# A change to a kernel

A Trainium2 kernel in raw Bass. Each change is traced through the code before it is run; then its result is given, and at the end why.

## The kernel

This version passes the check below. Parts that the changes do not touch are left out, as marked.

~~~python
import itertools
from contextlib import ExitStack
import concourse.bass as bass
from concourse import mybir
ALU = mybir.AluOpType
ACT = mybir.ActivationFunctionType
AXX = mybir.AxisListType.X
F32 = mybir.dt.float32
F32R = mybir.dt.float32r
BF16 = mybir.dt.bfloat16
I32 = mybir.dt.int32
U32 = mybir.dt.uint32
ds = bass.ds
P = 128
LN_EPS = 1e-5
CAPACITY_FACTOR = 1.25
TOP_K = 2
GN = 8
GROUPS = P // GN
# ... lines 20 to 24 left out
SG = GROUPS // STEPS
SC = SG * CPG
PAIR = 2
HALF = 64
BOTH = HALF + ROWS
# ... lines 30 to 35 left out
GCH = 35
GFIRST, GCYCLE = (5,), 4
RING = 9
# ... lines 39 to 43 left out
def gnn_ffn_kernel(nc, a, out, E):
    x, src, dst, pairs = a["x"], a["src"], a["dst"], a["pairs"]
    N, D = out.shape
    NX, _, F = a["W1"].shape
    T = -(-N // P)
    REST = N - (T - 1) * P
    KD, KF = D // P, F // P
# ... lines 51 to 68 left out
    GT = 3
    NG = (T - 1) // GT
    HELD, FIRST, SQUARED, FIX_FROM, EARLY = 24, 12, 22, 22, 16
    FIX_ENDS = [min(HELD, max(0, t + 1 - FIX_FROM)) for t in range(T)]
    ROOT_AT, KEY_AT = 13, 7
    SPLIT = HELD + 3
    HOT_AT, COUNT_AT = SPLIT + 1, SPLIT + 6
# ... lines 76 to 84 stand in the diff
    ND, NGATH, ITEMS = len(DENSE), len(GATHERED), GCH + 1
    NP = (ND + 1) // 2
    def even_runs(cols):
        at = 0
        while at < len(cols):
# ... lines 90 to 94 left out
    def picks(cols, every):
        for r in range(every):
            for at, n, col, step in even_runs(cols[r::every]):
                first = r + at * every
# ... lines 99 to 104 left out
    LAST = (ND - 1) % 2
    assert DENSE[ND - 3:] == [T - 3, T - 2, T - 1] and NGATH % len(GFIRST) == 0 and ROWS <= HALF
    def items(i, s):
        lo = FROM
# ... lines 109 to 116 left out
        m, lo, hi = items(i, s)
# ... lines 118 to 126 left out
    with ExitStack() as ctx:
        def sb(name, shape, dt=F32):
            return ctx.enter_context(nc.sbuf_tensor(name, shape, dt))
        def sem(name):
            return ctx.enter_context(nc.semaphore(name))
        x_parts = [(0, 4), (4, 12), (12, 24), (24, 36), (36, T)]
        ident = sb("ident", [P, P])
# ... lines 134 to 138 left out
        ones = sb("ones", [P, P])
# ... lines 140 to 175 left out
        scale = sb("scale", [P, T])
# ... lines 177 to 180 left out
        rstd = sb("rstd", [P, T])
        shift = sb("shift", [P, T])
# ... lines 183 to 189 left out
        route = sb("route", [1, 12, NX])
        route_ix = sb("route_ix", [1, 8], U32)
        zmean = sb("zmean", [P, KD])
# ... lines 193 to 205 stand in the diff
            def take(name, shape, dt=F32):
                size = 2 if dt == BF16 else WORD
                for n in shape[1:]:
                    size *= n
                t = nc.alloc_sbuf_tensor_at(name, shape, dt, offset=place_at[0])
                place_at[0] += -(-size // 64) * 64
# ... lines 212 to 222 stand in the diff
        total = room("total", [T, BOTH])
        cut = room("cut", [BOTH, NCUT, T])
# ... lines 225 to 228 left out
        block_key = room("block_key", [BOTH, NP])
        turned_x = room("turned_x", [P, 2, D])
# ... lines 231 to 245 stand in the diff
        fall = room("fall", [P, 1])
        iota_wide = room("iota_wide", [P, KEYS])
# ... lines 248 to 255 left out
        low_i = room("low_i", [P, COLS], I32)
        high_i = room("high_i", [P, COLS], I32)
# ... lines 258 to 264 stand in the diff
        hit = room("hit", [P, T, NRANGE])
        cand = room("cand", [P, T, NRANGE])
# ... lines 267 to 271 left out
        block_node = room("block_node", [P, T])
        table = room("table", [1, 3, T], I32)
# ... lines 274 to 289 stand in the diff
        b2w = room("b2w", [P, D])
        stf = room("stf", [P, GT, 6])
# ... lines 292 to 298 left out
        adj_ps, acc, zsum, rt_ps = banks[0:SG], banks[4:6], banks[6], banks[7]
# ... lines 300 to 304 left out
        zt_ps, h1_ps, y_ps = banks[0:2], banks[2:6], banks[6:8]
# ... lines 306 to 355 left out
        row_used = sem("row_used")
# ... lines 357 to 367 left out
        acc_ready = sem("acc_ready")
# ... lines 369 to 389 left out
        slot_free = sem("slot_free")
        zsum_ready = sem("zsum_ready")
# ... lines 392 to 398 stand in the diff
        x1b_first = sem("x1b_first")
        w2_in = [sem(f"w2_in{k}") for k in range(TOP_K)]
        w_split = sem("w_split")
        x1_in = [sem(f"x1_in{k}") for k in range(2)]
        shift_ready = sem("shift_ready")
        z_made = sem("z_made")
        prep = sem("prep")
        z_turned = sem("z_turned")
        zh_kept = sem("zh_kept")
        zl_kept = sem("zl_kept")
        h1_made = sem("h1_made")
        g_made = sem("g_made")
        gl_made = sem("gl_made")
# ... lines 412 to 419 left out
        N_WEIGHTS = 16 * 4
        N_LATE = 16 * 3
# ... lines 422 to 428 stand in the diff
        def hold(eng, semaphore, value):
            eng.wait_ge(semaphore, value)
            if not isinstance(value, int):
                eng.sem_inc(held, 1)
# ... lines 433 to 436 left out
        def sums_free(eng, d):
            eng.wait_ge(epi, d * EPI + (2 * EPI + 2))
# ... lines 439 to 446 left out
        def tab_made(eng):
            eng.wait_ge(lo_made, T - HELD)
            eng.wait_ge(lo_fixed, HELD)
        def is_dense(eng):
            eng.wait_ge(flag_ready, 1)
            return eng.value_load(flag[0:1, 0:1], min_val=0, max_val=EDGES + CPG * T * ROWS + T) == 0
        def by_runs(eng):
            eng.wait_ge(runs_flag_ready, 1)
            return eng.value_load(runs_flag[0:1, 0:1], min_val=0, max_val=EDGES + P * SEGS) == 0
        def block_edges(eng, d):
            return (eng.value_load(table[0:1, 0, ds(d, 1)], min_val=0, max_val=EDGES),
                    eng.value_load(table[0:1, 1, ds(d, 1)], min_val=1, max_val=MAXB),
# ... lines 459 to 470 stand in the diff
        def _(sp):
            sp.sem_inc(res_free, 2)
            sp.dma_start(dst_all[:, 0:COLS], dst[0:EDGES].rearrange("(p c) -> p c", p=P)).then_inc(edges_in, 16)
            with nc.allow_non_contiguous_dma(reason="the edge after each partition's last, once"):
# ... lines 475 to 486 left out
            def load_list(m):
                at = sp.value_load(list_starts[0:1, m:m + 1], min_val=0, max_val=2 * EDGES)
                sp.dma_start(lists[:, m % 2, :, :], pairs.rearrange("e s -> (e s)")[ds(at, 2 * P * GCH)].rearrange("(p c s) -> p c s", c=GCH, s=2)).then_inc(list_in[m % 2], 16)
            with sp.If(is_dense(sp)):
# ... lines 491 to 502 left out
                for d in range(T):
# ... lines 504 to 507 left out
                    if d in GATHERED[:NGATH - 2]:
                        m = GATHERED.index(d)
                        sp.wait_ge(row_used, (m + 1) * GCH)
                        load_list(m + 2)
                    if d == GATHERED[-1]:
                        sp.wait_ge(row_used, NGATH * GCH)
# ... lines 514 to 518 left out
            with sp.Else():
# ... lines 520 to 524 left out
                with sp.Fori(0, T) as d:
                    start, n, first = block_edges(sp, d)
                    with sp.Fori(0, n) as j:
                        b = first + j
                        at = nc.s_assert_within(start + j * BATCH, 0, EDGES, skip_runtime_bounds_check_because="a block's last batch starts before its last edge")
                        def edges(t, lo, hi):
                            return t[ds(at, BATCH)].rearrange("(p u) -> p u", u=U)[:, lo:hi]
                        for h, (lo, hi) in enumerate(PARTS):
                            sp.wait_ge(slot_free, b * U + hi)
                            sp.dma_start(src_ix[h][:, :], edges(src, lo, hi)).then_inc(src_in[h], 16)
# ... lines 535 to 543 stand in the diff
            def stored(kk, times):
                hold(sp, res_stored[kk], times * 16)
# ... lines 546 to 558 left out
        def _(pool):
            g = nc.gpsimd
            pool.sem_inc(x1_out, 2)
            pool.sem_inc(prep, 2 * PREP)
# ... lines 563 to 587 left out
            for i, node in enumerate(CUTS):
                cols = below[:, i, :].rearrange("p (j g) -> p j g", g=GROUPS)
                g.affine_select(out=cols, in_=cols, compare_op=ALU.is_gt, fill=0.0, base=node,
                                pattern=[[0, 2 * HALF // GROUPS], [GN, GROUPS]], channel_multiplier=-1).then_inc(consts, 1)
            def load_tile(d, k):
                g.dma_start(xin[:, k, :], x[ds(d * P, P), :]).then_inc(tile_in[k], 16)
# ... lines 594 to 596 left out
            def store_x1(d, k):
                hold(pool, epi, d * EPI + (2 * EPI + 5))
                g.dma_start(x1_dram[ds(d * P, P), :], x1[:, k, :]).then_inc(x1_stored[k], 16)
# ... lines 600 to 605 stand in the diff
            with pool.If(is_dense(pool)):
# ... lines 607 to 615 left out
                def gather(n):
# ... lines 617 to 621 left out
                    if n >= RING:
                        pool.wait_ge(row_used, n - RING + 1)
# ... lines 624 to 627 left out
                def ends(i):
# ... lines 629 to 635 left out
                    if i == FROM - 2:
                        for n in range(RING):
                            gather(n)
                pool.wait_ge(starts_ready, N_STARTS)
                for q in range(3):
# ... lines 641 to 651 stand in the diff
                    g.iota(buf[:, :], pattern, base=0, channel_multiplier=m, allow_small_or_imprecise_dtypes=True).then_inc(g_consts, 1)
                pool.wait_ge(table_ready, 1)
                pool.wait_ge(h_stored, 16)
                def gathers(d):
                    load_tile(d, 0)
                    _, n, first = block_edges(pool, d)
# ... lines 658 to 669 left out
                with pool.Fori(0, T) as d:
# ... lines 671 to 686 stand in the diff
            def powers(gr):
# ... lines 688 to 699 left out
        def _(dve):
# ... lines 701 to 711 left out
            dve.sem_inc(zl_kept, KD)
# ... lines 713 to 768 left out
            with dve.If(by_runs(dve)):
                for c in range(RSTEPS):
                    k, cols = c % 2, slice(c * SC, (c + 1) * SC)
# ... lines 772 to 932 left out
            with dve.If(is_dense(dve)):
# ... lines 934 to 1007 left out
                between = {}
# ... lines 1009 to 1029 left out
            with dve.Else():
# ... lines 1031 to 1079 left out
                def gathered_block(d, nodes):
                    _, n, first = block_edges(dve, d)
                    with dve.Fori(0, n) as j:
# ... lines 1083 to 1085 left out
                        v.tensor_scalar(dst_loc[:, :], dst_ix[:, :], block_node[:, ds(d, 1)], None, ALU.subtract).then_inc(loc_ready, 1)
# ... lines 1087 to 1100 left out
            rs = [0]
            def rstep(ins):
                rs[0] += 1
                ins.then_inc(rt, 1)
            def rsettled():
                dve.wait_ge(rt, rs[0])
            def row(i, n=NX):
# ... lines 1108 to 1113 stand in the diff
            rstep(v.scalar_tensor_tensor(out=row(0), in0=rt_ps[0:1, 0:NX], scalar=-1.0, in1=br[:, :], op0=ALU.mult, op1=ALU.subtract))
# ... lines 1115 to 1120 stand in the diff
            rstep(v.tensor_scalar(row(2), row(10), cell(2), float(N), ALU.mult, ALU.mult))
            rstep(v.tensor_scalar(row(1), row(10), cell(2), None, ALU.mult))
            rsettled()
            rstep(v.reciprocal(row(3), row(2)))
            rsettled()
            rstep(v.tensor_scalar(row(4), row(3), CAP, 1.0, ALU.mult, ALU.min))
            rsettled()
            rstep(v.scalar_tensor_tensor(out=row(5), in0=row(1), scalar=-1.0, in1=row(4), op0=ALU.mult, op1=ALU.mult))
            rsettled()
            rstep(v.tensor_reduce(cell(3), row(5), AXX, ALU.min))
            assert rs[0] == ROUTE_EXP[1]
            dve.wait_ge(rt_act, 2)
            rstep(v.max(row(7), row(6)))
# ... lines 1134 to 1159 stand in the diff
                    v.tensor_tensor(gl[:, k, c, 0:n], gf[:, c % GF, 0:n], gh[:, k, c, 0:n].bitcast(F32), ALU.subtract).then_inc(gl_made, 1)
            def bc(row, n):
                return row[:, :].rearrange("p (o d) -> p o d", o=1).to_broadcast([P, n, D])
            def prepare(g, k, n):
                dve.wait_ge(done, g * (2 * GT) + 2 * GT)
                dve.wait_ge(z_made, g * GT + n)
                v.tensor_tensor(zb[:, k, 0:n, :], zf[:, k, 0:n, :], bc(b2w, n), ALU.add).then_inc(prep, 1)
                v.tensor_tensor(x1b[:, k, 0:n, :], x1f[:, k, 0:n, :], bc(beta_bc, n), ALU.add).then_inc(prep, 1)
            def out_stats(g, k, m):
# ... lines 1169 to 1171 left out
                dve.wait_ge(prep, g * PREP + (2 * PREP + 1))
                dve.wait_ge(done, t * 2 + (2 * GT + 2))
                y = y_ps[(k * GT + m) % 2]
                v.tensor_tensor(pre[:, m, :], y[:, 0:D], zb[:, k, m, :], ALU.add).then_inc(norm, 1)
# ... lines 1176 to 1182 left out
                v.tensor_scalar(vare[:, ds(t, 1)], mvf[:, m, 1:2], LN_EPS, None, ALU.add).then_inc(norm, 1)
            def out_end(g, k, m):
                t = g * GT + m
                v.scalar_tensor_tensor(out=pre[:, m, :], in0=pre[:, m, :], scalar=mvf[:, m, 0:1], in1=gamma_bc[:, :],
                                       op0=ALU.subtract, op1=ALU.mult).then_inc(done, 1)
                dve.wait_ge(pow_ready, t + 1)
                dve.wait_ge(done, t * 2 + (4 * GT + 1))
                dve.wait_ge(prep, g * PREP + (2 * PREP + 2))
# ... lines 1191 to 1193 left out
            def output(g, k, n, between=None):
                out_stats(g, k, 0)
                if between:
                    between()
                for m in range(1, n):
# ... lines 1199 to 1214 stand in the diff
            rsettled()
            rstep(v.scalar_tensor_tensor(out=b2w[:, :], in0=b2e[:, 1, :], scalar=wts[:, 1:2], in1=b2w[:, :],
                                         op0=ALU.mult, op1=ALU.add))
# ... lines 1218 to 1224 stand in the diff
            assert rs[0] == ROUTE_END
            dve.wait_ge(z_made, GT)
            v.tensor_tensor(zb[:, 0, :, :], zf[:, 0, :, :], bc(b2w, GT), ALU.add).then_inc(prep, PREP)
# ... lines 1228 to 1240 left out
        def _(act):
            s = nc.scalar
            act.sem_inc(bank_kept, SG)
            act.sem_inc(zh_kept, KD)
# ... lines 1245 to 1248 left out
            s.activation(unused_rise[:, :], rise[:, :], ACT.Relu, scale=-1.0, accum_out=fall[:, :]).then_inc(fall_made, 1)
# ... lines 1250 to 1268 left out
            def tile_step(t, then=None):
# ... lines 1270 to 1276 left out
                if t == HELD - 2:
                    act.wait_ge(root_in, 2)
                    s.activation(sd1[:, FIRST:T], scale[:, FIRST:T], ACT.Sqrt).then_inc(root_made, 1)
                for i in range(FIX_ENDS[t - 1] if t else 0, FIX_ENDS[t]):
                    fix(i)
                if t == ROOT_AT:
                    act.wait_ge(deg_kept, 1)
                    s.activation(sd[:, :], deg_sb[:, :], ACT.Sqrt, bias=ones[:, 0:1]).then_inc(root_made, 1)
                    act.wait_ge(root_in, 1)
                    s.activation(sd1[:, 0:FIRST], scale[:, 0:FIRST], ACT.Sqrt).then_inc(root_made, 1)
                if t == KEY_AT:
                    act.wait_ge(iota_made, 3)
                    s.copy(iota_key[:, :, :], iota_wide[:, :].rearrange("p (n o) -> p n o", o=1).to_broadcast([P, KEYS, PAIR])).then_inc(key_made, 1)
# ... lines 1290 to 1293 left out
            def last_tiles(between):
                for t in range(SPLIT, T):
                    tile_step(t, between.get(t))
            def deviation(d):
# ... lines 1298 to 1303 stand in the diff
                    s.copy(turned[:, q % 2, :, :].rearrange("p v r -> p (v r)"), edge_ps).then_inc(turned_kept, 1)
                def keep_counts(b, k, s_):
                    for j in range(SG // 2):
                        act.wait_ge(bank_ready, b * (STEPS * SG) + (s_ * SG + 2 * j + 2 + 2 * SG))
                        at = (s_ * SG + 2 * j) * GN
                        s.copy(adj[k][:, :].rearrange("p (q n) -> p q n", n=P)[:, :, at:at + 2 * GN].rearrange("p q (b n) -> p q b n", b=2),
# ... lines 1310 to 1314 left out
                def hot_rows(i, s_):
                    made = chunks(i, s_) if i < ND else []
                    for n in made:
# ... lines 1318 to 1320 left out
                        if n >= RING:
                            act.wait_ge(row_used, n - RING + 1)
                        s.activation(hot_row[:, u, :], iota[:, :], ACT.Square, bias=own_dst[:, c:c + 1]).then_inc(squared, 1)
                    if made:
                        act.wait_ge(squared, made[-1] + 1)
                        first, n = made[0] % RING, len(made)
                        for lo, hi in ((first, min(first + n, RING)), (0, max(first + n - RING, 0))):
                            if hi > lo:
                                hot = hot_row[:, lo:hi, :].rearrange("p u n -> p (u n)")
                                s.activation(hot, hot.bitcast(F32), ACT.Relu, scale=-1.0, bias=ones[:, 0:1]).then_inc(hot_row_made, hi - lo)
# ... lines 1331 to 1345 left out
                keep_first(GROUPS - 1)
                for b in range(1, ND):
# ... lines 1348 to 1374 stand in the diff
                        act.wait_ge(y_made, g * GT + GT)
                    act.wait_ge(h1_made, g * CF + (c + 1))
                    bias = b1e[:, c // KF, c % KF:c % KF + 1]
# ... lines 1378 to 1395 stand in the diff
            gelus(0, 0, GT * P, range(2, CF))
            act.wait_ge(rt, ROUTE_WTS)
            for k in range(TOP_K):
                act.wait_ge(w2_in[k], 16)
                s.activation(W2h[:, k, :, :], W2e[:, k, :, :], ACT.Copy, scale=wts[:, k:k + 1]).then_inc(w_split, 1)
            half = CF // 2
# ... lines 1402 to 1413 left out
        def _(pe):
            mm = nc.tensor.matmul
# ... lines 1416 to 1419 left out
            pe.sem_inc(z_turned, 2)
# ... lines 1421 to 1423 left out
            for q in range(KD):
                last = mm(cum_ps[:, 0:D], ones[:, :], W[:, q, 1:D + 1], start=(q == 0), stop=(q == KD - 1))
            last.then_inc(w_mean, 1)
            def turn_x(t):
# ... lines 1428 to 1432 left out
                for q in range(KD):
                    last = nc.tensor.transpose(turn_ps[t % 2][:, q * P:(q + 1) * P], xs[:, t, q * P:(q + 1) * P], ident[:, :])
                last.then_inc(x_turned, 1)
            def make_h(t):
# ... lines 1437 to 1441 left out
                for q in range(KD):
                    last = mm(h_ps[t % 2][:, 0:D + 1], xT[t % 4][:, q * P:(q + 1) * P], W[:, q, :], start=(q == 0), stop=(q == KD - 1))
# ... lines 1444 to 1458 left out
            with pe.If(by_runs(pe)):
                for c in range(RSTEPS):
                    k = c % 2
                    pe.wait_ge(ones_ready, c * 2 + 2)
                    for q in range(SC):
                        last = mm(deg[:, 0:T], hot_src[:, k, :, q], hot_run[k][:, q // PAIR, :, q % PAIR],
# ... lines 1465 to 1469 left out
            with pe.Else():
                pe.wait_ge(consts, N_CONSTS)
                mm(deg[:, 0:T], zero[:, :], zero[:, 0:T], start=True, stop=True)
                def count(c, k):
                    pe.wait_ge(ones_ready, c * 2 + 2)
                    for q in range(SC):
                        last = mm(deg[:, 0:T], hot_src[:, k, :, q], hot_blk[k][:, :, q], start=False, stop=True, skip_group_check=True)
# ... lines 1477 to 1486 left out
            mm(cum_ps[0:T, 0:BOTH], deg_sb[:, :], ones[:, 0:BOTH], start=True, stop=True).then_inc(cum_made, 1)
# ... lines 1488 to 1490 left out
            for i in range(NCUT):
                last = mm(off_ps[0:BOTH, i * T:(i + 1) * T], below[:, i, 0:BOTH], deg_sb[:, :], start=False, stop=True, skip_group_check=True)
            last.then_inc(off_made, 1)
# ... lines 1494 to 1497 left out
            mm(flag_ps[0:1, 0:1], lost[0:ROWS, :], ones[0:ROWS, 0:1], start=False, stop=True).then_inc(flag_made, 1)
            tiles(at + 4, SPLIT)
            pe.wait_ge(weights_in, N_WEIGHTS)
            def logits():
                pe.wait_ge(rt, 1)
                for q in range(KD):
                    last = mm(rt_ps[0:1, 0:NX], zmean[:, q:q + 1], Wr[:, q, :], start=(q == 0), stop=(q == KD - 1))
                last.then_inc(rt_pe, 1)
            def zacc_sums():
                mm(zsum[:, 0:KD], ones[:, :], shift_sum[:, :].to_broadcast([P, KD]), start=True, stop=True, skip_group_check=True)
                for q in range(KD):
                    mm(zsum[:, q:q + 1], zacc[:, q * P:(q + 1) * P], ones[:, 0:1], start=False, stop=True, skip_group_check=True)
            def last_shift():
                pe.wait_ge(shift_ready, 3)
                mm(zsum[:, 0:KD], ones[0:REST, :], shift[0:REST, T - 1:T].to_broadcast([REST, KD]), start=False, stop=True, skip_group_check=True).then_inc(zsum_ready, 1)
# ... lines 1513 to 1518 stand in the diff
                    pe.wait_ge(decoded, q * 4 + 5)
                    if q:
                        pe.wait_ge(turned_kept, q)
                    for i, row in enumerate((place_row, key_row)):
                        last = mm(edge_ps[:, i * BOTH:(i + 1) * BOTH], row[:, :], order[:, :], start=True, stop=True)
                    last.then_inc(edges_turned, 1)
                def count_edges(b, s):
                    kk = s % 2
                    pe.wait_ge(hot_ready, b * ((1 + CPG) * STEPS) + (1 + CPG) * (s + 1))
                    for g in range(SG):
                        pe.wait_ge(bank_kept, b * (STEPS * SG) + (s * SG + g + 1))
                        for j, (lo, hi) in enumerate(WIN):
                            last = mm(adj_ps[g][:, lo:hi], hot_src[:, kk, :, j * SG + g], hot_win[kk][j][:, g // PAIR, :, g % PAIR],
                                      start=(j == 0), stop=True, skip_group_check=True)
                        last.then_inc(bank_ready, 1)
                def count_first(i):
# ... lines 1535 to 1538 left out
                    for j, (lo, hi) in enumerate(WIN):
                        last = mm(first_ps[i % 3][:, lo:hi], hot_src[:, s % 2, :, j * SG + g], hot_win[s % 2][j][:, g // PAIR, :, g % PAIR],
                                  start=(j == 0), stop=True, skip_group_check=True)
                    last.then_inc(bank_ready, 1)
                def add_rows(i, lo, hi):
                    k, d = i % 2, DENSE[i]
                    order_of = [q for q in range(T) if q != d] + [d]
                    for at in range(lo, hi):
# ... lines 1547 to 1549 left out
                        last = mm(acc[k][:, :], adj[k][:, q * P:(q + 1) * P], tab[:, q, :], start=(at == 0), stop=(at == T - 1), skip_group_check=True)
# ... lines 1551 to 1553 left out
                def add_gathered(i, s):
                    m, lo, hi = items(i, s)
                    for j in range(lo, hi):
# ... lines 1557 to 1561 left out
                        if j < GCH:
                            pe.wait_ge(hot_row_made, n + 1)
                            pe.wait_ge(row_in[n % RING], n // RING * 16 + 16)
                            mm(acc_row[:, :], hot_row[:, n % RING, :], row[:, n % RING, :], start=(j == 0), stop=False, skip_group_check=True).then_inc(row_used, 1)
                        else:
                            mm(acc_row[:, :], ident_r[:, :], tab[:, GATHERED[m], :], start=False, stop=True, skip_group_check=True).then_inc(acc_ready, 1)
# ... lines 1568 to 1587 left out
                        count_first(t - COUNT_AT)
                tab_made(pe)
# ... lines 1590 to 1595 stand in the diff
                zacc_sums()
                pe.wait_ge(epi, (T + 2) * EPI)
                for q in range(KD):
                    mm(zsum[:, q:q + 1], x1[0:REST, (T - 1) % 2, q * P:(q + 1) * P], rstd[0:REST, T - 1:T], start=False, stop=True, skip_group_check=True)
# ... lines 1600 to 1602 left out
            with pe.Else():
# ... lines 1604 to 1607 left out
                for k in range(2):
                    last = nc.tensor.transpose(lim_ps[k][0:T, 0:P], lim[:, k, :], ident[:, :])
                last.then_inc(lim_turned, 1)
                pe.wait_ge(g_pro, G_SPAN)
                for k, (col, mat) in enumerate(((0, ident[0:T, 0:T]), (3, ident[0:T, 0:T]), (3, before[:, 0, :]))):
                    last = mm(table_ps[k], span[:, col:col + 1], mat, start=True, stop=True)
                last.then_inc(table_made, 1)
                pe.wait_ge(table_ready, 1)
                with pe.Fori(0, T) as d:
                    _, n, first = block_edges(pe, d)
                    pe.wait_ge(epi, d * EPI + EPI + 2)
                    mm(acc[0][:, :], ident_r[:, :], tile(tab, d), start=True, stop=True)
                    with pe.Fori(0, n) as j:
                        b = first + j
                        for u in range(U):
                            pe.wait_ge(onehot_ready, b * U + (u + 1 + U))
                            pe.wait_ge(rows_in[u], (b + 1) * 16)
# ... lines 1625 to 1654 stand in the diff
            def output(g, k, n, between=None):
                pe.wait_ge(rt, ROUTE_END)
                pe.wait_ge(gl_made, g * CF + (CF + GF))
                for m in range(n):
                    if m == 1 and between:
# ... lines 1660 to 1662 left out
                    for c in range(CF):
                        mm(y[:, 0:2 * D], gh[:, k, c, m * P:(m + 1) * P], W2s[:, c // KF, c % KF, :, :].rearrange("p h d -> p (h d)"),
                           start=(c == 0), stop=False, skip_group_check=True)
                        last = mm(y[:, 0:D], gl[:, k, c, m * P:(m + 1) * P], W2h[:, c // KF, c % KF, :],
                                  start=False, stop=(c == CF - 1), skip_group_check=True)
# ... lines 1668 to 1679 stand in the diff
            output(1, 1, GT, lambda: turn_z(3, 1, GT))
            with pe.Fori(1, NG // 2 - 1) as i:
                for k in range(2):
                    hidden(i * 2 + (k + 1), 1 - k, GT * P)
                    output(i * 2 + k, k, GT, lambda: turn_z(i * 2 + (k + 2), k, GT))
# ... lines 1685 to 1718 left out
~~~

## The check

Each version is built for the chip and then run in the instruction-level simulator with its race detector on. The run must end, and the outputs must be finite and agree with the reference within bounds. A version can fail by a data race, a semaphore race, a deadlock, NaN or inf, wrong values, a read of memory that it has not written, or a refusal by the build. The simulator fills memory that was never written with NaN and refuses most reads of bytes that still belong to an earlier tile.

## Change 1, to the kernel above

~~~diff
--- before.py
+++ after.py
@@ -76,9 +76,10 @@
     assert COUNT_AT + GROUPS == T
     assert FIX_ENDS[-1] == HELD and FIX_ENDS[HELD - 1] < FIRST
     ROOT = float(D) ** 0.5
-    WARM = (12, 12, 2)
+    WARM = (9, 8, 4)
     CF = TOP_K * KF
     GF = 4
+    EARLY_W1 = 2
     GATHERED = sorted(d for first in GFIRST for d in range(first, T - 3, GCYCLE))
     FROM = 2
     DENSE = [d for d in range(T) if d not in GATHERED]
@@ -193,13 +194,14 @@
         wts = sb("wts", [P, TOP_K])
         b1e = sb("b1e", [P, TOP_K, KF])
         WORD = 4
-        TAB_AT = nc.sbuf_usable_end - (T * 2 * D + 2 * P * T) * WORD
-        TAB_AT -= TAB_AT % 64
-        ADJ_AT = TAB_AT + T * 2 * D * WORD
-        REGION_END = ADJ_AT + 2 * P * T * WORD
-        RING_AT = TAB_AT - RING * (2 * D + P) * WORD - 2 * GCH * 2 * WORD - 64
+        ADJ_AT = nc.sbuf_usable_end - (T * 2 * D + 2 * P * T) * WORD
+        ADJ_AT -= ADJ_AT % 64
+        TAB_AT = ADJ_AT + 2 * P * T * WORD
+        REGION_END = TAB_AT + T * 2 * D * WORD
+        W1_AT = ADJ_AT - EARLY_W1 * KD * F * WORD
+        assert (NX - EARLY_W1) * KD * F <= P * T and LAST == 1
+        RING_AT = ADJ_AT - RING * (2 * D + P) * WORD - 2 * GCH * 2 * WORD - 64
         RING_AT -= RING_AT % 64
-        print("SB", nc.sbuf_base, RING_AT, TAB_AT)
         assert nc.sbuf_base <= RING_AT, (nc.sbuf_base, RING_AT)
         def tenants(at, end=REGION_END):
             place_at = [at]
@@ -212,11 +214,11 @@
                 assert place_at[0] <= end
                 return t
             return take
-        room = tenants(RING_AT, TAB_AT)
+        room = tenants(RING_AT, ADJ_AT)
         row = room("row", [P, RING, 2 * D], F32R)
         hot_row = room("hot_row", [P, RING, P], F32R)
         lists = room("lists", [P, 2, GCH, 2], I32)
-        room = tenants(RING_AT, TAB_AT)
+        room = tenants(RING_AT, ADJ_AT)
         W = room("W", [P, KD, D + 1])
         below = room("below", [P, NCUT, 2 * HALF])
         before = room("before", [T, NCUT, T])
@@ -231,15 +233,17 @@
         iota_blk = room("iota_blk", [P, T, PAIR], BF16)
         xstats = room("xstats", [P, T, 6])
         xmv = room("xmv", [P, T, 2])
-        room = tenants(RING_AT, TAB_AT)
+        W1a = tenants(W1_AT, TAB_AT)("W1a", [P, NX, KD, F])
+        room = tenants(RING_AT, W1_AT)
         gamma_bc, beta_bc = (room(n, [P, D]) for n in ("gamma_bc", "beta_bc"))
         b1_rows = room("b1_rows", [NX * KF, P])
+        x1f, zf = (room(n, [P, 2, GT, D]) for n in ("x1f", "zf"))
         tab = tenants(TAB_AT)("tab", [P, T, 2 * D], F32R)
         room = tenants(ADJ_AT)
         adj = [room(f"adj{k}", [P, P * T], F32R) for k in range(2)]
         xs = tenants(ADJ_AT)("xs", [P, T, D])
         y_tab = tenants(TAB_AT)("y_tab", [P, HELD, 2 * D])
-        room = tenants(TAB_AT + EARLY * 2 * D * WORD, ADJ_AT)
+        room = tenants(TAB_AT + EARLY * 2 * D * WORD)
         dst_all = room("dst_all", [P, COLS + 1], I32)
         rise = room("rise", [P, COLS])
         unused_rise = room("unused_rise", [P, COLS], BF16)
@@ -258,7 +262,7 @@
         low7 = room("low7", [P, COLS], BF16)
         high = room("high", [P, COLS], BF16)
         xT = [turned_x[:, 0, :], turned_x[:, 1, :], x1[:, 0, :], x1[:, 1, :]]
-        room = tenants(ADJ_AT)
+        room = tenants(ADJ_AT, TAB_AT)
         rows = room("rows", [P, U, 2 * D])
         onehot = room("onehot", [P, U, P])
         dst_gen = room("dst_gen", [P, COLS], I32)
@@ -274,16 +278,17 @@
         src_ix = [room(f"src_ix{h}", [P, hi - lo], I32) for h, (lo, hi) in enumerate(PARTS)]
         dst_ix = room("dst_ix", [P, U], I32)
         dst_loc = room("dst_loc", [P, U])
-        room = tenants(TAB_AT)
-        W1e = room("W1e", [P, TOP_K, KD, F])
+        room = tenants(ADJ_AT)
+        gl = room("gl", [P, 2, CF, GT * P], F32R)
+        assert 2 * CF * GT * P >= (NX - EARLY_W1) * KD * F
         W2e = room("W2e", [P, TOP_K, KF, D])
         W1h, W1l = (room(n, [P, TOP_K, KD, F], F32R) for n in ("W1h", "W1l"))
         W2s = room("W2s", [P, TOP_K, KF, 2, D], F32R)
         W2h, W2l = W2s[:, :, :, 0, :], W2s[:, :, :, 1, :]
         zTh, zTl = (room(n, [P, 2, KD, GT * P], F32R) for n in ("zTh", "zTl"))
-        gh, gl = (room(n, [P, 2, CF, GT * P], F32R) for n in ("gh", "gl"))
+        gh = room("gh", [P, 2, CF, GT * P], F32R)
         gf = room("gf", [P, GF, GT * P])
-        x1f, zf, zb, x1b = (room(n, [P, 2, GT, D]) for n in ("x1f", "zf", "zb", "x1b"))
+        zb, x1b = (room(n, [P, 2, GT, D]) for n in ("zb", "x1b"))
         pre = room("pre", [P, GT, D])
         res = room("res", [P, 2, D])
         b2e = room("b2e", [P, TOP_K, D])
@@ -392,7 +397,7 @@
         rt = sem("rt")
         rt_pe = sem("rt_pe")
         rt_act = sem("rt_act")
-        w1_in = [sem(f"w1_in{k}") for k in range(TOP_K)]
+        w1_in = sem("w1_in")
         b1_turned = sem("b1_turned")
         b1_ready = sem("b1_ready")
         b2_in = [sem(f"b2_in{k}") for k in range(TOP_K)]
@@ -422,7 +427,8 @@
         EPI = 8
         NORM = 5
         PREP = 2
-        ROUTE_IX, ROUTE_W, ROUTE_WTS, ROUTE_W1, ROUTE_B2, ROUTE_END = 12, 16, 17, 19, 21, 23
+        ROUTE_IX, ROUTE_W, ROUTE_W1, ROUTE_WTS, ROUTE_B2, ROUTE_END = 12, 18, 20, 21, 23, 25
+        LOW_W1 = (15, 19)
         ROUTE_EXP = (3, 10, 14)
         G_LIM, G_SPAN = 9, 15
         block = ctx.enter_context(nc.Block())
@@ -459,12 +465,14 @@
                     eng.value_load(table[0:1, 2, ds(d, 1)], min_val=0, max_val=MAXB * T))
         def x1_group(g, n):
             return x1_dram[ds(g * (GT * P), n * P), :].rearrange("(t p) d -> p t d", p=P)
-        def load_W1(eng, k):
+        def chosen(eng, k):
+            return eng.value_load(route_ix[0:1, k:k + 1], min_val=0, max_val=NX - 1)
+        HALF_F = [slice(h * F // 2, (h + 1) * F // 2) for h in range(2)]
+        def first_layer(e, cols):
+            return W1a[:, ds(e, 1), :, cols].rearrange("p o k f -> p (o k) f")
+        def load_W2(eng, k):
             eng.wait_ge(rt, ROUTE_IX)
-            e = eng.value_load(route_ix[0:1, k:k + 1], min_val=0, max_val=NX - 1)
-            eng.dma_start(W1e[:, k, :, :], a["W1"][ds(e, 1), :, :].rearrange("e (k p) f -> p (e k) f", p=P)).then_inc(w1_in[k], 16)
-            return e
-        def load_W2(eng, k, e):
+            e = chosen(eng, k)
             eng.dma_start(b2e[:, k, :], a["b2"][ds(e, 1), :].to_broadcast([P, D])).then_inc(b2_in[k], 16)
             eng.dma_start(W2e[:, k, :, :], a["W2"][ds(e, 1), :, :].rearrange("e (k p) d -> p (e k) d", p=P)).then_inc(w2_in[k], 16)
         @block.sync
@@ -535,9 +543,7 @@
                             if h == 0:
                                 sp.wait_ge(dst_free, b + 1)
                                 sp.dma_start(dst_ix[:, :], edges(dst, 0, U)).then_inc(dst_in, 16)
-            e = load_W1(sp, 0)
-            sp.wait_ge(w1_in[1], 16)
-            load_W2(sp, 0, e)
+            load_W2(sp, 0)
             def store(t, kk, n):
                 sp.wait_ge(done, t * 2 + (2 * GT * 2 + 2))
                 sp.dma_start(out[ds(t * P, n), :], res[0:n, kk, :]).then_inc(res_stored[kk], 16)
@@ -600,6 +606,9 @@
             def finish_x1(k, stored):
                 hold(pool, x1_stored[k], stored)
                 pool.sem_inc(x1_out, 1)
+            def load_W1(lo, hi):
+                for e in range(lo, hi):
+                    g.dma_start(W1a[:, e, :, :], a["W1"][e, :, :].rearrange("(k p) f -> p k f", p=P)).then_inc(w1_in, 16)
             def load_x1():
                 for k in range(2):
                     g.dma_start(x1f[:, k, :, :], x1_group(k, GT)).then_inc(x1_in[k], 16)
@@ -641,11 +650,14 @@
                     load_edges(q)
                 for i in range(ND):
                     ends(i)
-                pool.wait_ge(acc_ready, T)
+                pool.wait_ge(row_used, NGATH * GCH)
+                load_W1(0, EARLY_W1)
                 for d in (2 * GT - 2, 2 * GT - 1):
                     landed, value = x1_landed(d)
                     pool.wait_ge(landed, value)
                 load_x1()
+                pool.wait_ge(acc_ready, T - 1)
+                load_W1(EARLY_W1, NX)
             with pool.Else():
                 tab_made(pool)
                 for buf, pattern, m in ((gpos, [[RANGE, NRANGE]], COLS), (block_node, [[P, T]], 0), (batch_starts, [[BATCH, MAXB]], 0)):
@@ -671,16 +683,16 @@
                     gathers(d)
                 pool.wait_ge(acc_ready, T)
                 pool.wait_ge(x1_out, T + 2)
+                load_W1(0, NX)
                 load_x1()
             def power(t):
                 hold(pool, norm, t * NORM + 3 * NORM)
                 g.tensor_tensor(rstdf[:, ds(t, 1)], vare[:, ds(t, 1)], neg_half[:, :], ALU.pow).then_inc(pow_ready, 1)
-            e = load_W1(pool, 1)
+            load_W2(pool, 1)
             pool.wait_ge(x1_out, T + 2)
             pool.wait_ge(x1b_first, 1)
             hold(pool, z_made, GT)
             g.dma_start(x1f[:, 0, :, :], x1_group(2, GT)).then_inc(x1_in[0], 16)
-            load_W2(pool, 1, e)
             def load_next(gr, k, n):
                 hold(pool, prep, gr * PREP + 3 * PREP)
                 g.dma_start(x1f[:, k, 0:n, :], x1_group(gr + 2, n)).then_inc(x1_in[k], 16)
@@ -1108,6 +1120,17 @@
                 return route[0:1, i, 0:n]
             def cell(i):
                 return route[0:1, 8, i:i + 1]
+            def low_z(g, k, n, q):
+                dve.wait_ge(zh_kept, g * KD + (KD + q + 1))
+                v.tensor_tensor(zTl[:, k, q, 0:n], zt_ps[q][:, 0:n], zTh[:, k, q, 0:n].bitcast(F32), ALU.subtract).then_inc(zl_kept, 1)
+            def split_z(g, k, n):
+                for q in range(KD):
+                    low_z(g, k, n, q)
+            def low_W1(k, e):
+                for h, cols in enumerate(HALF_F):
+                    dve.wait_ge(w_split, 2 * k + h + 1)
+                    rstep(v.tensor_tensor(W1l[:, k, :, cols], first_layer(e, cols), W1h[:, k, :, cols].bitcast(F32), ALU.subtract))
+            low_z(0, 0, GT * P, 0)
             dve.wait_ge(zsum_ready, 1)
             rstep(v.tensor_scalar(zmean[:, :], zsum[:, 0:KD], 1.0 / N, None, ALU.mult))
             dve.wait_ge(rt_pe, 1)
@@ -1115,6 +1138,7 @@
             rsettled()
             rstep(v.tensor_reduce(cell(0), row(0), AXX, ALU.min))
             assert rs[0] == ROUTE_EXP[0]
+            low_z(0, 0, GT * P, 1)
             dve.wait_ge(rt_act, 1)
             rstep(v.reciprocal(cell(2), cell(1)))
             rsettled()
@@ -1134,26 +1158,25 @@
             rsettled()
             rstep(v.max_index(route_ix[:, :], row(7), row(6)))
             assert rs[0] == ROUTE_IX
+            rsettled()
+            e0 = chosen(dve, 0)
             rstep(v.reciprocal(cell(5), cell(4)))
             rsettled()
             rstep(v.tensor_scalar(row(9, TOP_K), row(7, TOP_K), cell(5), -1.0, ALU.mult, ALU.mult))
-            assert rs[0] == ROUTE_EXP[2]
+            assert rs[0] == ROUTE_EXP[2] and rs[0] + 1 == LOW_W1[0]
+            low_W1(0, e0)
+            e1 = chosen(dve, 1)
             dve.wait_ge(rt_act, 3)
             rstep(v.reciprocal(cell(7), cell(6)))
             rsettled()
             rstep(v.tensor_scalar(row(11, TOP_K), row(10, TOP_K), cell(7), None, ALU.mult))
             assert rs[0] == ROUTE_W
-            dve.wait_ge(rt_pe, 2)
-            rstep(v.tensor_copy(wts[:, :], rt_ps[:, 64:64 + TOP_K]))
-            rsettled()
             dve.wait_ge(b1_turned, 1)
-            for k in range(TOP_K):
-                e = dve.value_load(route_ix[0:1, k:k + 1], min_val=0, max_val=NX - 1)
+            for k, e in enumerate((e0, e1)):
                 v.tensor_copy(b1e[:, k, :], zsum[:, ds(e * KF + P, KF)]).then_inc(b1_ready, 1)
-            def split_z(g, k, n):
-                for q in range(KD):
-                    dve.wait_ge(zh_kept, g * KD + (KD + q + 1))
-                    v.tensor_tensor(zTl[:, k, q, 0:n], zt_ps[q][:, 0:n], zTh[:, k, q, 0:n].bitcast(F32), ALU.subtract).then_inc(zl_kept, 1)
+            assert rs[0] + 1 == LOW_W1[1]
+            low_W1(1, e1)
+            assert rs[0] == ROUTE_W1 and TOP_K == 2
             def split_g(g, k, n, tiles=range(CF)):
                 for c in tiles:
                     dve.wait_ge(g_made, g * (2 * CF) + (2 * c + 10))
@@ -1199,16 +1222,16 @@
                     out_stats(g, k, m)
                     out_end(g, k, m - 1)
                 out_end(g, k, n - 1)
-            split_z(0, 0, GT * P)
             dve.wait_ge(x1_in[0], 16)
             dve.wait_ge(late_in, N_LATE)
             v.tensor_tensor(x1b[:, 0, :, :], x1f[:, 0, :, :], bc(beta_bc, GT), ALU.add).then_inc(x1b_first, 1)
-            for k in range(TOP_K):
-                dve.wait_ge(w_split, k + 1)
-                rstep(v.tensor_tensor(W1l[:, k, :, :], W1e[:, k, :, :], W1h[:, k, :, :].bitcast(F32), ALU.subtract))
-            assert rs[0] == ROUTE_W1 and TOP_K == 2
+            rsettled()
             split_g(0, 0, GT * P, range(2))
             split_z(1, 1, GT * P)
+            dve.wait_ge(rt_pe, 2)
+            rstep(v.tensor_copy(wts[:, :], rt_ps[:, 64:64 + TOP_K]))
+            assert rs[0] == ROUTE_WTS
+            rsettled()
             for k in range(TOP_K):
                 dve.wait_ge(b2_in[k], 16)
             rstep(v.tensor_scalar(b2w[:, :], b2e[:, 0, :], wts[:, 0:1], None, ALU.mult))
@@ -1218,7 +1241,7 @@
             assert rs[0] == ROUTE_B2
             split_g(0, 0, GT * P, range(2, CF))
             for k in range(TOP_K):
-                dve.wait_ge(w_split, TOP_K + k + 1)
+                dve.wait_ge(w_split, 2 * TOP_K + k + 1)
                 rstep(v.scalar_tensor_tensor(out=W2l[:, k, :, :], in0=W2e[:, k, :, :], scalar=wts[:, k:k + 1],
                                              in1=W2h[:, k, :, :].bitcast(F32), op0=ALU.mult, op1=ALU.subtract))
             dve.wait_ge(x1b_first, 1)
@@ -1298,6 +1321,22 @@
                 act.wait_ge(epi, d * EPI + (2 * EPI + 7))
                 s.copy(mean[:, ds(d, 1)], mvb[:, 0:1]).then_inc(sd2_made, 1)
                 s.activation(sd[:, 0:1], mvb[:, 1:2], ACT.Sqrt, bias=eps[:, :]).then_inc(sd2_made, 1)
+            def normalise_again(g, k, n, loaded, first=0):
+                act.wait_ge(x1_in[k], loaded)
+                act.wait_ge(z_turned, g + 1)
+                act.wait_ge(prep, g * PREP + PREP)
+                for m in range(first, n):
+                    t = g * GT + m
+                    s.activation(zf[:, k, m, :], x1f[:, k, m, :], ACT.Identity, scale=rstd[:, ds(t, 1)], bias=shift[:, ds(t, 1)]).then_inc(z_made, 1)
+            def keep_z(g, k, n):
+                act.wait_ge(z_turned, g + 3)
+                for q in range(KD):
+                    s.copy(zTh[:, k, q, 0:n], zt_ps[q][:, 0:n]).then_inc(zh_kept, 1)
+            def first_groups():
+                act.wait_ge(shift_ready, 1)
+                normalise_again(0, 0, GT, 16)
+                normalise_again(1, 1, GT, 16)
+                keep_z(0, 0, GT * P)
             with act.If(is_dense(act)):
                 def keep_edges(q):
                     act.wait_ge(edges_turned, q + 2)
@@ -1348,27 +1387,18 @@
                     counts(b)
                 deviation(T - 3)
                 deviation(T - 2)
+                first_groups()
                 act.wait_ge(epi, (T - 1) * EPI + (2 * EPI + 7))
                 s.activation(sd[:, 0:1], mvb[:, 1:2], ACT.Sqrt, bias=eps[:, :]).then_inc(sd2_made, 1)
             with act.Else():
                 last_tiles({})
                 with act.Fori(0, T) as d:
                     deviation(d)
+                first_groups()
             def exponents(i, out, in_, n, least, total_at):
                 act.wait_ge(rt, ROUTE_EXP[i])
                 s.activation(route[0:1, out, 0:n], route[0:1, in_, 0:n], ACT.Exp, bias=least, scale=-1.0,
                              accum_out=route[0:1, 8, total_at:total_at + 1]).then_inc(rt_act, 1)
-            def normalise_again(g, k, n, loaded, first=0):
-                act.wait_ge(x1_in[k], loaded)
-                act.wait_ge(z_turned, g + 1)
-                act.wait_ge(prep, g * PREP + PREP)
-                for m in range(first, n):
-                    t = g * GT + m
-                    s.activation(zf[:, k, m, :], x1f[:, k, m, :], ACT.Identity, scale=rstd[:, ds(t, 1)], bias=shift[:, ds(t, 1)]).then_inc(z_made, 1)
-            def keep_z(g, k, n):
-                act.wait_ge(z_turned, g + 3)
-                for q in range(KD):
-                    s.copy(zTh[:, k, q, 0:n], zt_ps[q][:, 0:n]).then_inc(zh_kept, 1)
             def gelus(g, k, n, tiles):
                 for c in tiles:
                     if c == 0:
@@ -1378,18 +1408,17 @@
                     s.activation(gh[:, k, c, 0:n], h1_ps[c % 4][:, 0:n], ACT.Gelu, bias=bias).then_inc(g_made, 1)
                     act.wait_ge(gl_made, g * CF + (c + 1))
                     s.activation(gf[:, c % GF, 0:n], h1_ps[c % 4][:, 0:n], ACT.Gelu, bias=bias).then_inc(g_made, 1)
+            def high_W1(k, e):
+                for cols in HALF_F:
+                    s.copy(W1h[:, k, :, cols], first_layer(e, cols)).then_inc(w_split, 1)
             exponents(0, 10, 0, NX, route[0:1, 8, 0:1], 1)
-            act.wait_ge(shift_ready, 3)
-            normalise_again(0, 0, GT - 1, 16)
             exponents(1, 6, 5, NX, route[0:1, 8, 3:4], 4)
-            normalise_again(0, 0, GT, 16, GT - 1)
+            act.wait_ge(w1_in, NX * 16)
+            act.wait_ge(rt, ROUTE_IX)
+            high_W1(0, chosen(act, 0))
             exponents(2, 10, 9, TOP_K, route[0:1, 9, 0:1], 6)
             s.activation(sd1[:, 0:1], eps[:, :], ACT.Gelu)
-            keep_z(0, 0, GT * P)
-            normalise_again(1, 1, GT, 16)
-            for k in range(TOP_K):
-                act.wait_ge(w1_in[k], 16)
-                s.copy(W1h[:, k, :, :], W1e[:, k, :, :]).then_inc(w_split, 1)
+            high_W1(1, chosen(act, 1))
             act.wait_ge(b1_ready, TOP_K)
             gelus(0, 0, GT * P, range(2))
             keep_z(1, 1, GT * P)
@@ -1513,6 +1542,14 @@
             def stay_warm(n):
                 for _ in range(n):
                     mm(banks[2][:, :], hot_src[:, 0, :, 0], hot_key[:, 0, 0:512], start=True, stop=True)
+            def turn_z(g, k, n):
+                pe.wait_ge(z_made, g * GT + n)
+                pe.wait_ge(zh_kept, g * KD + KD)
+                pe.wait_ge(zl_kept, g * KD + KD)
+                for m in range(n):
+                    for q in range(KD):
+                        last = nc.tensor.transpose(zt_ps[q][:, m * P:(m + 1) * P], zf[:, k, m, q * P:(q + 1) * P], ident[:, :])
+                last.then_inc(z_turned, 1)
             pe.wait_ge(flag_ready, 1)
             with pe.If(is_dense(pe)):
                 def turn_edges(q):
@@ -1590,6 +1627,7 @@
                 pe.wait_ge(bank_kept, SG + GROUPS)
                 for i in range(ND):
                     window(i)
+                turn_z(0, 0, GT)
                 stay_warm(WARM[0])
                 pe.wait_ge(zsum_done, T + 1)
                 pe.wait_ge(shift_ready, 2)
@@ -1625,30 +1663,27 @@
                             mm(acc[0][:, :], onehot[:, u, :], rows[:, u, :], start=False, stop=True, skip_group_check=True).then_inc(slot_free, 1)
                     pe.wait_ge(slot_free, (first + n + 1) * U)
                     pe.sem_inc(acc_ready, 1)
+                turn_z(0, 0, GT)
                 pe.wait_ge(zsum_done, T + 2)
                 pe.wait_ge(shift_ready, 2)
                 zacc_sums()
                 last_shift()
                 logits()
-            def turn_z(g, k, n):
-                pe.wait_ge(z_made, g * GT + n)
-                pe.wait_ge(zh_kept, g * KD + KD)
-                pe.wait_ge(zl_kept, g * KD + KD)
-                for m in range(n):
-                    for q in range(KD):
-                        last = nc.tensor.transpose(zt_ps[q][:, m * P:(m + 1) * P], zf[:, k, m, q * P:(q + 1) * P], ident[:, :])
-                last.then_inc(z_turned, 1)
-            def hidden(g, k, n):
+            def hidden(g, k, n, between=None):
                 pe.wait_ge(zl_kept, g * KD + 2 * KD)
                 for e in range(TOP_K):
-                    pe.wait_ge(w_split, e + 1)
+                    if e and between:
+                        between()
                     for f in range(KF):
                         c = e * KF + f
+                        half, opens = f * 2 // KF, f % (KF // 2) == 0
+                        if opens:
+                            pe.wait_ge(w_split, 2 * e + half + 1)
                         pe.wait_ge(g_made, g * (2 * CF) + (2 * c + 2))
                         terms = [(W1h, z, q) for q in range(KD) for z in (zTh, zTl)] + [(W1l, zTh, q) for q in range(KD)]
                         for i, (w, z, q) in enumerate(terms):
-                            if f == 0 and i == 2 * KD:
-                                pe.wait_ge(rt, ROUTE_WTS + 1 + e)
+                            if opens and i == 2 * KD:
+                                pe.wait_ge(rt, LOW_W1[e] + half)
                             last = mm(h1_ps[c % 4][:, 0:n], w[:, e, q, f * P:(f + 1) * P], z[:, k, q, 0:n],
                                       start=(i == 0), stop=(i == len(terms) - 1))
                         last.then_inc(h1_made, 1)
@@ -1668,12 +1703,12 @@
                     last.then_inc(y_made, 1)
             pe.wait_ge(late_in, N_LATE)
             nc.tensor.transpose(zsum[:, P:P + NX * KF], b1_rows[:, :], ident[0:NX * KF, 0:NX * KF]).then_inc(b1_turned, 1)
-            turn_z(0, 0, GT)
-            pe.wait_ge(rt, ROUTE_W)
-            mm(rt_ps[:, 64:64 + TOP_K], ones[0:1, :], route[0:1, 11, 0:TOP_K], start=True, stop=True).then_inc(rt_pe, 1)
             turn_z(1, 1, GT)
             stay_warm(WARM[2])
-            hidden(0, 0, GT * P)
+            def share_weights():
+                pe.wait_ge(rt, ROUTE_W)
+                mm(rt_ps[:, 64:64 + TOP_K], ones[0:1, :], route[0:1, 11, 0:TOP_K], start=True, stop=True).then_inc(rt_pe, 1)
+            hidden(0, 0, GT * P, share_weights)
             hidden(1, 1, GT * P)
             output(0, 0, GT, lambda: turn_z(2, 0, GT))
             hidden(2, 0, GT * P)
~~~

### Trace

1. Hunks, in order.
- WARM becomes (9, 8, 4); EARLY_W1 is added.
- The tab and adj regions swap order. W1a is placed across ADJ_AT, x1f and zf move into the ring region, and gl moves to ADJ_AT in front of W2e. W1e is dropped.
- `w1_in` becomes one semaphore. The rt milestones are renumbered and LOW_W1 is added.
- load_W1 loads all experts from pool. load_W2 does its own index load.
- DVE gets low_z and low_W1 early, and the wts copy late. ACT gets first_groups and high_W1.
- PE moves turn_z(0) before the sums and share_weights into hidden(0). Waits on W1 go by halves.

2. Numbers. COUNT_AT = 33 and GROUPS = 16 give T = 49. `zt_ps` has two banks indexed by q, and `tab` rows of 2*D fill one bank, so D = 256, KD = 2, GT = 3, NG = 16. NX and F are not printed. The sizes NX = 8, F = 512 (KF = 4, CF = 8) are used as a trial; the printed asserts guard them: (8-2)*1024 = 6144 <= 128*49 = 6272, and 2*8*384 = 6144 >= 6144.

3. Space. One adj tile is 25088 B and the pair is 50176 B, a multiple of 64, so TAB_AT stays aligned. `xs` is 49*256*4 = 50176 B, exactly the adj pair. RING_AT is ADJ_AT - 23680: row 18432, hot_row 4608 and lists 576 make 23616. W1_AT is ADJ_AT - 8192, so the late ring room holds 15488 B; gamma and beta 2048, b1_rows 512, x1f and zf 12288 make 14848. It fits. W1a is 32768 B and ends at ADJ_AT + 24576, below TAB_AT. The rooms for dst_all and rows keep their old sizes.

4. Does the early W1 DMA overwrite live ring data? It covers row slots at the end, hot_row and lists. Pool waits `row_used, NGATH * GCH`, incremented by each matmul that reads a row and a hot_row. The lists were consumed by gathers that those matmuls waited for through `row_in`, and by DVE's write of `own_dst`, which those matmuls follow through `own_dst_made` and `hot_row_made`. The same wait precedes `load_x1`, which now lands on old row slots. Closed by that wait.

5. Do experts 2..7 overwrite adj[0] while it is read? The load waits `acc_ready, T - 1`. The Trainium skill's TensorE page says matmuls complete in program order. Dense blocks finish in order, so the one outstanding block is at worst ND-1, and `LAST == 1` puts it in adj[1]. ND-2 has finished reading adj[0], and ACT writes no later block there. Bytes 0..24576 stay inside adj[0].

6. Else path: pool waits acc_ready T and x1_out T+2 before load_W1 and load_x1, so rows and onehot are dead.

7. zTh and zTl lie at ADJ_AT + 65536 onward, inside tab, and zTh is now written before the last epilogue's Sqrt. The initial value is 2 and the increment is on the last transpose of turn_z(0), which follows `window(i)` for all i, hence every tab read by PE. zTl waits zh_kept. Ordered.

8. PSUM banks 0 and 1 for the early turn_z. They held adj_ps. z_made 3 comes from ACT activations issued after its keep_counts copies, and the final window needs those counts. stay_warm uses bank 2. ACT copies zt_ps[0] then zt_ps[1]; low_z q=0 waits zh_kept 3 and reads bank 0 while ACT may read bank 1; q=1 waits 4. No shared bank.

9. Deadlock in the dense arm? ACT runs deviation(T-2), then first_groups, then the last Sqrt. first_groups needs x1_in, shift_ready 1 and z_turned 3. PE's windows need acc of T-1, whose slot was freed by the epilogue of T-3, served already. The last Sqrt feeds only the T-1 epilogue, so PE can reach turn_z. Two inputs lie in omitted lines: the increment of shift_ready to 1, and ends(i) on pool. Values 2 and 3 are waited on separately, 3 for the last tile's shift alone, which fits 1 coming before that epilogue. The old wait for acc_ready T after `ends` would have been pointless had ends(ND-1) waited for T-1's epilogue. Nothing printed makes a cycle.

10. normalise_again(0) and (1) need tiles 0..5 of rstd and shift. prep starts at 4 and needs 2, then 4; z_turned starts at 2 and needs 1, then 2. Pool waits x1_landed for d = 4 and 5 before load_x1. The relaxation of shift_ready from 3 to 1 rests on the omitted producer, but 3 concerned the column T-1.

11. Count rt. max_index is 12. rsettled precedes `chosen(dve, 0)`. Reciprocal 13, tensor_scalar 14 = ROUTE_EXP[2]. low_W1(0) gives 15, 16. Reciprocal 17, scale 18 = ROUTE_W. low_W1(1) gives 19, 20 = ROUTE_W1. wts is 21, b2w 22 and 23, W2l 24 and 25 = ROUTE_END. Every assert agrees; LOW_W1 = (15, 19) matches PE's waits per half.

12. The ACT side: exponents(0), (1), then w1_in 128 (eight DMAs, only the full sum waited), rt 12, high_W1(0) gives w_split 1, 2; exponents(2) waits rt 14, which DVE reaches without w_split. high_W1(1) gives 3, 4; W2h gives 5, 6 and DVE waits 2*TOP_K+k+1 = 5, 6. No cycle.

13. PE: turn_z(1) waits z_made 6, zh_kept 4, zl_kept 4, all supplied. hidden(0) e=0 uses c = 0..3 with g_made 2..8, covered by the initial credit that split_g's `2 * c + 10` implies. share_weights waits rt 18, which needs nothing of hidden. c=4 waits g_made 10 from gelus(range(2)); c=6 waits 14, from gelus after keep_z(1), whose z_turned 4 is given. DVE reaches rt_pe 2 after split_z(1). ACT waits rt 21 only after all gelus. Closed.

14. gl overlays experts 2..7. The first gl write is split_g after rsettled (rt 20, own W1a reads done) and after DVE waited w_split 4 (ACT reads done). W2e starts at +24576, past W1a; its DMA waits rt 12, which follows zsum_ready and so all adj reads. W1h and W1l are at +32768..49152 inside adj[1], dead by then.

15. Operands: `W1a[:, ds(e, 1), :, cols]` merges o and k because o has size 1 and stride KD*F; partitions come from dim 0. Both inputs of the subtraction are SBUF tiles starting at partition 0. e is bounded by NX - 1. The share matmul writes bank 7 after DVE's logits read (rt 18 is later). b1's transpose in bank 6 follows zmean through rt 1.

16. The riskiest access is the late W1 DMA over adj[0], closed by `acc_ready, T - 1` with `LAST == 1`; next is first_groups ahead of the last Sqrt, with its producer of shift_ready unseen. The printed lines show no fault, so a pass is forecast.

Verdict before the run: it passes the check (chance of passing: 82 in 100).

### Result

The version passed the check. It also gave the right result on a Trainium2 chip.

## Why change 1 passed

A near version failed with a data race:

~~~text
RaceCondition: Single-core race (core 0)
WRITE(gl_117) without proper synchronization with prior op READ(W1a_66) which is DVE instruction #1391, but this WRITE is only synchronized with DVE instructions through #1390.
Prior Instruction I-5016 : DVE TensorTensor out=[dt.float32r@W1l_120_set+1024:[[2048, 128], [512, 2], [1, 256]]] in=[dt.float32@W1a_66_set:R[DVE_tmp_5021][[8192, 128], [512, 2], [1, 256]], dt.float32@W1h_119_set+1024:[[2048, 128], [512, 2], [1, 256]]] op=AluOpType.subtract  update:S[rt]++1
[cut]
~~~

From that version to this one:

~~~diff
--- before.py
+++ after.py
@@ -1226,4 +1226,5 @@
             dve.wait_ge(late_in, N_LATE)
             v.tensor_tensor(x1b[:, 0, :, :], x1f[:, 0, :, :], bc(beta_bc, GT), ALU.add).then_inc(x1b_first, 1)
+            rsettled()
             split_g(0, 0, GT * P, range(2))
             split_z(1, 1, GT * P)
~~~

The easiest place to break is the memory that `gl` shares with `W1a`. Both cover the bytes from `ADJ_AT`, where experts 2 to 7 lie. DVE's `low_W1(1, e1)` reads `W1a` there and raises `rt` to 19 and 20. DVE's next rt wait in program order is the `rsettled()` in front of `split_g(0, 0, GT * P, range(2))`. It waits for rt 20, so both reads are finished before the first `gl` write.

The near version differs only by that line. Its message names the pair: `WRITE(gl_117)` against `READ(W1a_66)` by I-5016. The output offset 1024 in `W1l` fits k = 1, first half, which gives rt 19. Without the line, the last rt wait on DVE covered only 17. Later waits probably covered the instructions up to #1390 through `b1_ready` and `g_made`, but not #1391.

The rule comes from the message: a DVE write needs proven completion of an earlier DVE read of those bytes, and issue order alone does not count. ACT's reads of `W1a` are covered by DVE's waits for `w_split` 3 and 4. The Trainium skill's VectorE page measures stale read-after-write on one engine; harm on a chip from this write-after-read is not run.

The trace in hindsight. The forecast was right. Step 14 decided it: "The first gl write is split_g after rsettled (rt 20, own W1a reads done)". Step 2's trial sizes are supported by the message: a `W1a` row of 8192 elements and a `W1l` row of 2048 fit NX = 8 and F = 512. Step 16 ranked the late W1 load as riskiest, while the near version broke at the pair of step 14. Step 9 rested on left-out lines for `shift_ready` and `ends(i)`, and step 10 on the same producer. The passing simulator run settles the doubt about a deadlock there for the run made, and the chip run gave the right result.

To carry over. When a buffer is placed over another that the same DVE queue reads, check that completion of the last such read is proven to DVE before its first write, here by a wait for that read's increment, since this checker does not accept queue order for it.
